# Phase D hidden-activation buffers split and re-placed, with the first hidden load moved into the end of phase C

A Trainium2 kernel in raw Bass, reviewed for correctness before it was run.

## The reference

~~~python
import numpy as np
import jax
import jax.numpy as jnp
def _softmax(x, axis=-1):
    return jax.nn.softmax(x, axis=axis)
def _gelu(x):
    return jax.nn.gelu(x, approximate=True)
def _silu(x):
    return jax.nn.silu(x)
def _sigmoid(x):
    return jax.nn.sigmoid(x)
def _layernorm(x, axis=-1, eps=1e-05):
    m = jnp.mean(x, axis=axis, keepdims=True)
    v = jnp.var(x, axis=axis, keepdims=True)
    return (x - m) / jnp.sqrt(v + eps)
def _scatter_add(tgt, idx, src, axis=0):
    return tgt.at[idx].add(src)
def _segment_sum(src, seg, n):
    return jax.ops.segment_sum(src, seg, n)
kernel_name = 'mk_flamingo_gated_d1_seqx_r2_3d3e7c'
def setup_inputs(seed: int=0):
    np.random.seed(seed)
    _w = jnp.asarray
    def _rec_inputs():
        import jax
        import jax.numpy as jnp
        _rk = jax.random.key(seed)
        x = -0.0003929 + 0.9999 * jax.random.normal(jax.random.fold_in(_rk, 1), (8, 224, 1024), jnp.float32)
        _lenS = 224 - jax.random.randint(jax.random.fold_in(_rk, 7), (8,), 0, max(1, 224 // 4) + 1, jnp.int32)
        _lenS2 = 750 - jax.random.randint(jax.random.fold_in(_rk, 8), (8,), 0, max(1, 750 // 4) + 1, jnp.int32)
        _ctx_2048P = jax.random.normal(jax.random.fold_in(_rk, 11), (8, 16, 1024), jnp.float32)
        _ctx_2048c = jax.random.dirichlet(jax.random.fold_in(_rk, 511), 0.3 * jnp.ones((16,), jnp.float32), (8, 750))
        _ctx_2048t = jnp.einsum('bsk,bkd->bsd', _ctx_2048c, _ctx_2048P)
        _ctx_2048t = _ctx_2048t * jax.lax.rsqrt(jnp.mean(jnp.square(_ctx_2048t)) + 1e-12) * 0.953939
        ctx_2048 = -0.000514642 + 1.00011 * (_ctx_2048t + 0.3 * jax.random.normal(jax.random.fold_in(_rk, 611), (8, 750, 1024), jnp.float32))
        _g = jax.random.normal(jax.random.fold_in(_rk, 9001), (2, 1), jnp.float32)
        _g = jnp.sign(_g) * jnp.maximum(jnp.abs(_g), 1.0) + (_g == 0) * 1.0
        g_xattn = _g[0]
        g_ffn = _g[1]
        return (x, ctx_2048, g_xattn, g_ffn)
    x, ctx_2048, g_xattn, g_ffn = _rec_inputs()
    def _L0_xattn_setup():
        import jax, jax.numpy as jnp
        import numpy as np
        DIM = 1024
        NHEADS = 32
        HEAD_DIM = DIM // NHEADS
        EPS = 1e-06
        def _rmsnorm(t):
            return t * jax.lax.rsqrt(jnp.mean(t * t, axis=-1, keepdims=True) + EPS)
        key = jax.random.key(seed)
        kx, kc, kq, kk, kv = jax.random.split(key, 5)
        x = jax.random.normal(kx, (2, 2048, DIM), dtype=jnp.float32)
        context = jax.random.normal(kc, (2, 256, DIM), dtype=jnp.float32)
        std = 0.02
        Wq = jax.random.normal(kq, (DIM, DIM), dtype=jnp.float32) * std
        Wk = jax.random.normal(kk, (DIM, DIM), dtype=jnp.float32) * std
        Wv = jax.random.normal(kv, (DIM, DIM), dtype=jnp.float32) * std
        return {'x': x, 'context': context, 'Wq': Wq, 'Wk': Wk, 'Wv': Wv}
    _L0_xattn_all = _L0_xattn_setup()
    _L0_xattn_in = {k: v for k, v in _L0_xattn_all.items() if k in ('Wq', 'Wk', 'Wv')}
    del _L0_xattn_all
    def _L0_ffn_setup():
        import jax, jax.numpy as jnp
        import numpy as np
        EPS = 1e-08
        def _quantize(w):
            gamma = jnp.mean(jnp.abs(w))
            return jnp.clip(jnp.round(w / (gamma + EPS)), -1.0, 1.0)
        def _bitlinear(x, w):
            return jnp.matmul(x, _quantize(w).T)
        key = jax.random.key(seed)
        k1, k2, k3, k4 = jax.random.split(key, 4)
        d, h = (1024, 2816)
        x = jax.random.normal(k1, (4, 1024, d), dtype=jnp.float32)
        w1 = jax.random.normal(k2, (h, d), dtype=jnp.float32)
        w2 = jax.random.normal(k3, (h, d), dtype=jnp.float32)
        w3 = jax.random.normal(k4, (d, h), dtype=jnp.float32)
        return {'x': x, 'w1': w1, 'w2': w2, 'w3': w3}
    _L0_ffn_all = _L0_ffn_setup()
    _L0_ffn_in = {k: v for k, v in _L0_ffn_all.items() if k in ('w1', 'w2', 'w3')}
    del _L0_ffn_all
    return {'x': x, 'ctx_2048': ctx_2048, 'g_xattn': g_xattn, 'g_ffn': g_ffn, 'L0_xattn_Wq': _L0_xattn_in['Wq'], 'L0_xattn_Wk': _L0_xattn_in['Wk'], 'L0_xattn_Wv': _L0_xattn_in['Wv'], 'L0_ffn_w1': _L0_ffn_in['w1'], 'L0_ffn_w2': _L0_ffn_in['w2'], 'L0_ffn_w3': _L0_ffn_in['w3']}
def reference(x, ctx_2048, g_xattn, g_ffn, L0_xattn_Wq, L0_xattn_Wk, L0_xattn_Wv, L0_ffn_w1, L0_ffn_w2, L0_ffn_w3):
    import jax
    import jax.numpy as jnp
    def _L0_xattn_ref(x, context, Wq, Wk, Wv):
        import jax, jax.numpy as jnp
        import numpy as np
        DIM = 1024
        NHEADS = 32
        HEAD_DIM = DIM // NHEADS
        EPS = 1e-06
        def _rmsnorm(t):
            return t * jax.lax.rsqrt(jnp.mean(t * t, axis=-1, keepdims=True) + EPS)
        b, n, _ = x.shape
        m = context.shape[1]
        q = x @ Wq.T
        k_raw = context @ Wk.T
        v_raw = context @ Wv.T
        q = q.reshape(b, n, NHEADS, HEAD_DIM).transpose(0, 2, 1, 3)
        kv = jnp.concatenate([k_raw, v_raw], axis=-1)
        kv = kv.reshape(b, m, NHEADS, HEAD_DIM, 2)
        k = kv[..., 0].transpose(0, 2, 1, 3)
        v = kv[..., 1].transpose(0, 2, 1, 3)
        q = _rmsnorm(q)
        k = _rmsnorm(k)
        scale = HEAD_DIM ** (-0.5)
        scores = jnp.einsum('bhnd,bhmd->bhnm', q, k) * scale
        attn = jax.nn.softmax(scores, axis=-1)
        out = jnp.einsum('bhnm,bhmd->bhnd', attn, v)
        return out.transpose(0, 2, 1, 3).reshape(b, n, NHEADS * HEAD_DIM)
    def _L0_ffn_ref(x, w1, w2, w3):
        import jax, jax.numpy as jnp
        import numpy as np
        EPS = 1e-08
        def _quantize(w):
            gamma = jnp.mean(jnp.abs(w))
            return jnp.clip(jnp.round(w / (gamma + EPS)), -1.0, 1.0)
        def _bitlinear(x, w):
            return jnp.matmul(x, _quantize(w).T)
        x1 = _bitlinear(x, w1)
        x2 = _bitlinear(x, w2)
        hidden = jax.nn.sigmoid(x1) * x2
        return _bitlinear(hidden, w3)
    x = x + jnp.tanh(g_xattn[0]) * _L0_xattn_ref(_layernorm(x, axis=-1), ctx_2048, L0_xattn_Wq, L0_xattn_Wk, L0_xattn_Wv)
    x = x + jnp.tanh(g_ffn[0]) * _L0_ffn_ref(_layernorm(x, axis=-1), L0_ffn_w1, L0_ffn_w2, L0_ffn_w3)
    return x
_drawn_inputs = setup_inputs
def setup_inputs(seed=0):
    import zlib
    import numpy as np
    out = dict(_drawn_inputs(seed))
    spreads = {}
    factors = {}
    for name, (base, spread) in spreads.items():
        noise = np.random.default_rng([zlib.crc32(name.encode()), seed]).standard_normal(out[name].shape)
        drawn = base * np.exp(spread * noise) if base else spread * noise
        out[name] = jnp.asarray(drawn.astype(out[name].dtype))
    for name, factor in factors.items():
        out[name] = (out[name] * factor).astype(out[name].dtype)
    return out
~~~

## The kernel before

This version passed the check below.

Parts that the change does not touch are left out, as marked.

~~~python
from contextlib import ExitStack
import concourse.bass as bass
from concourse import mybir
ALU = mybir.AluOpType
ACT = mybir.ActivationFunctionType
AX_X = mybir.AxisListType.X
F32 = mybir.dt.float32
F32R = mybir.dt.float32r
F16 = mybir.dt.float16
BF16 = mybir.dt.bfloat16
P = 128
B, S, D = 8, 224, 1024
SK = 750
NH, DH = 32, 32
F = 2816
KC = D // P
TOK = B * S
NT = TOK // P
KT, KW = 6, 125
G, HG = 4, 8
GC = HG * DH
U = G * B
NQ = 4 * KT
VW = 3 * DH + 1
SHIFT = 5
LAG = 3
LNLAG = 3
QROWS = (P, S - P)
LT = 112
NL = TOK // LT
FJ = F // P
CH = ((0, 512), (512, 512), (1024, 512), (1536, 256))
MP = 2 * P
NM = TOK // MP
WPAIRS = 3 * FJ // 2
LN_EPS, RMS_EPS, Q_EPS = 1e-5, 1e-6, 1e-8
SCALE = float(DH) ** -0.5
ROOT = float(DH) ** 0.5
# ... lines 39 to 42 left out
def flamingo_kernel(nc, x_d, ctx_d, wq_d, wkv_d, wffn_d, gates_d, out_d):
    qst_d = nc.dram_tensor("q_stacks", [G, P, HG, TOK], F16, kind="Internal").ap()
    att_d = nc.dram_tensor("attention", [U, S, GC], F32, kind="Internal").ap()
    cn_d = nc.dram_tensor("x1_normalised", [TOK, 2, D], F16, kind="Internal").ap()
    x1_d = nc.dram_tensor("x_after_attention", [TOK, D], F32, kind="Internal").ap()
    hid_d = nc.dram_tensor("hidden", [P, FJ, 2, TOK], F16, kind="Internal").ap()
    top = ExitStack()
    def sem(name):
        return top.enter_context(nc.semaphore(name))
    def sb(scope, name, shape, dt):
        return scope.enter_context(nc.sbuf_tensor(name, shape, dt))
    with top:
        ident = sb(top, "ident", [P, P], F32)
        identh = sb(top, "identh", [P, P], F16)
        ones = sb(top, "ones", [P, P], F32)
        mhalf = sb(top, "mhalf", [P, 16], F32)
# ... lines 59 to 74 left out
        ps = top.enter_context(nc.psum_tensor("ps", [P, 8, 512], F32))
# ... lines 76 to 91 left out
        qhat = sb(pa, "qhat", [P, 16, DH], F32)
        qnat = sb(pa, "qnat", [P, 2, 16, 4, DH], F16)
        qTs = sb(pa, "qTs", [P, 2, 16, P], F16)
        bst = sb(pa, "bst", [P, 2, 6], F32)
        bag = sb(pa, "bag", [P, 2, 2], F32)
        vep = sb(pa, "vep", [P, 1], F32)
        xrs = sb(pa, "xrs", [P, 2, 1], F32)
        qss = sb(pa, "qss", [P, 16], F32)
        qms = sb(pa, "qms", [P, 16], F32)
        qrs = sb(pa, "qrs", [P, 16], F32)
        pa.close()
        pb = ExitStack()
        craw = sb(pb, "craw", [P, 3, KC, KW], F32)
        chi = sb(pb, "chi", [P, 2, KC, KW], F32R)
        clo = sb(pb, "clo", [P, 2, KC, KW], F32R)
        kst = sb(pb, "kst", [P, 2, HG, SK], F16)
        val = sb(pb, "val", [P, 2, KT, HG, VW], BF16)
        qT = sb(pb, "qT", [P, 2, HG, S], F16)
        pf = sb(pb, "pf", [P, 6, 2 * S], F32)
        phi = sb(pb, "phi", [P, 6, 2, S], F16)
        plo = sb(pb, "plo", [P, 6, 2, S], F16)
        ksq = sb(pb, "ksq", [P, HG, DH], F32)
        khat = sb(pb, "khat", [P, HG, DH], F32)
        knat = sb(pb, "knat", [P, 2, HG, 4, DH], F16)
        vres = sb(pb, "vres", [P, HG, DH], F32)
        kss = sb(pb, "kss", [P, HG], F32)
        kms = sb(pb, "kms", [P, HG], F32)
        krs = sb(pb, "krs", [P, HG], F32)
        gbuf = sb(pb, "gbuf", [P, 2, 2, D], F32)
        pb.close()
        ab.close()
        def ln_slot_memory(scope, n):
            return (sb(scope, f"cx{n}", [LT, D], F32), sb(scope, f"ca{n}", [LT, D], F32),
                    sb(scope, f"cn{n}", [LT, 2, D], F16))
        ln_mem = {2: ln_slot_memory(top, 2), 3: ln_slot_memory(top, 3)}
        early = ExitStack()
        ln_mem[1] = ln_slot_memory(early, 1)
        ln_mem[0] = ln_slot_memory(early, 0)
        early.close()
        w3q = sb(top, "w3q", [P, FJ, D], BF16)
        pc = ExitStack()
        xnTh = sb(pc, "xnTh", [P, KC, TOK], F16)
        xnTl = sb(pc, "xnTl", [P, KC, TOK], F16)
        stage = sb(pc, "stage", [LT, 4, 2, D], F16)
        wraw = sb(pc, "wraw", [P, 2, 3, D], F32)
        wneg = sb(pc, "wneg", [P, D], BF16)
        w12q = sb(pc, "w12q", [P, 2, 2, KC, P], BF16)
        sg = sb(pc, "sg", [P, 2, 512], F32)
        hf = sb(pc, "hf", [P, 2, 512], F32)
        hh = sb(pc, "hh", [P, 2, 2, 512], F16)
        pc.close()
        pd = ExitStack()
        hid = sb(pd, "hid", [P, 2, FJ, 2, MP], F16)
        x1b = sb(pd, "x1b", [P, 2, D], F32)
        ob = sb(pd, "ob", [P, 2, D], F32)
        pd.close()
        consts_ready = sem("consts_ready")
        gates_in = sem("gates_in"); tanh_ready = sem("tanh_ready")
        wq_in = [sem(f"wq_in{i}") for i in range(4)]
        wqhi_ready = sem("wqhi_ready"); wqlo_ready = sem("wqlo_ready")
        x_in = [sem(f"x_in{i}") for i in range(2)]
        mv_ready = sem("mv_ready"); vep_ready = sem("vep_ready")
        xrs_ready = sem("xrs_ready"); xn_ready = sem("xn_ready"); xT_ready = sem("xT_ready")
        xhi_ready = sem("xhi_ready"); xlo_ready = sem("xlo_ready")
        q_ready = sem("q_ready"); qsq_ready = sem("qsq_ready"); qss_ready = sem("qss_ready")
        qms_ready = sem("qms_ready"); qrs_ready = sem("qrs_ready"); qhat_ready = sem("qhat_ready")
        qhi_ready = sem("qhi_ready"); qlo_ready = sem("qlo_ready"); qT_ready = sem("qT_ready")
        qTa_ready = sem("qTa_ready"); qTb_ready = sem("qTb_ready")
        q_saved = [sem(f"q_saved{i}") for i in range(2)]
        wk_in = sem("wk_in"); wkhi_ready = sem("wkhi_ready"); wklo_ready = sem("wklo_ready")
        ctx_in = [sem(f"ctx_in{i}") for i in range(3)]
        q_in = [sem(f"q_in{i}") for i in range(2)]
        gw_in = [sem(f"gw_in{i}") for i in range(2)]
        chi_ready = sem("chi_ready"); clo_ready = sem("clo_ready"); kv_ready = sem("kv_ready")
        ksq_ready = sem("ksq_ready"); kss_ready = sem("kss_ready"); kms_ready = sem("kms_ready")
        krs_ready = sem("krs_ready"); khat_ready = sem("khat_ready"); khi_ready = sem("khi_ready")
        klo_ready = sem("klo_ready"); kT_ready = sem("kT_ready"); kst_ready = sem("kst_ready")
        v1_ready = sem("v1_ready"); vres_ready = sem("vres_ready"); v2_ready = sem("v2_ready")
        v3_ready = sem("v3_ready")
        s_ready = sem("s_ready"); p_ready = sem("p_ready"); phi_ready = sem("phi_ready")
        plo_ready = sem("plo_ready"); pv_done = sem("pv_done"); o_ready = sem("o_ready")
        pool_step = sem("pool_step"); att_ready = sem("att_ready")
        att_saved = [sem(f"att_saved{i}") for i in range(2)]
        gsum_ready = sem("gsum_ready"); gmat_ready = sem("gmat_ready")
        gall_ready = sem("gall_ready"); thr_step = sem("thr_step")
        lx_in = [sem(f"lx_in{i}") for i in range(4)]
        x1_ready = sem("x1_ready"); ln_saved = [sem(f"ln_saved{i}") for i in range(4)]
        stage_in = [sem(f"stage_in{i}") for i in range(4)]
        lmv_ready = sem("lmv_ready"); lve_ready = sem("lve_ready")
        lrs_ready = sem("lrs_ready"); cn_ready = sem("cn_ready"); cnh_ready = sem("cnh_ready")
        cnl_ready = sem("cnl_ready"); cnT_ready = sem("cnT_ready")
        xnTh_ready = sem("xnTh_ready"); xnTl_ready = sem("xnTl_ready")
        w_in = [sem(f"w_in{i}") for i in range(2)]
        wneg_ready = sem("wneg_ready"); wquant_ready = sem("wquant_ready")
        h_ready = sem("h_ready"); sg_ready = sem("sg_ready"); hf_ready = sem("hf_ready")
        hh_ready = sem("hh_ready"); hl_ready = sem("hl_ready")
        hid_saved = [sem(f"hid_saved{i}") for i in range(2)]
        hid_in = [sem(f"hid_in{i}") for i in range(2)]
        x1_in = [sem(f"x1_in{i}") for i in range(2)]
        y_ready = sem("y_ready"); ob_ready = sem("ob_ready")
        out_saved = [sem(f"out_saved{i}") for i in range(2)]
        def tiles_of_x(eng, step):
            for i in range(2):
                step(i, i, False)
            with eng.Fori(1, NT // 2 - 1) as pair:
                for s in range(2):
                    step(pair * 2 + s, s, False)
            for i in (NT - 2, NT - 1):
                step(i, i % 2, i)
        def units(eng, unit, group=None):
            if group:
                group(0)
            for u in range(4):
                unit(u, u % 2, min(u, 2), u, 0, False)
            with eng.Fori(2, B // 2) as pair:
                for s in range(2):
                    unit(pair * 2 + s, s, 2, pair * 2 + s, 0, False)
            with eng.Fori(1, G - 1) as g:
                if group:
                    group(g)
                with eng.Fori(0, B // 2) as pair:
                    for s in range(2):
                        unit(g * B + pair * 2 + s, s, 2, pair * 2 + s, g, False)
            if group:
                group(G - 1)
            for b in range(B):
                unit((G - 1) * B + b, b % 2, 2, b, G - 1, b >= LNLAG)
            unit(U, 0, U, None, None, False)
            unit(U + 1, 1, U + 1, None, None, False)
        def projects(k):
            return k < U
# ... lines 223 to 228 left out
        LN_FIRST = {10: 2, 11: 4, 12: 7, 13: 8}
        LN_SLOT = {10: 2, 11: 3, 12: 1, 13: 0, 14: 2, 15: 3}
# ... lines 231 to 240 left out
        X_TRANSPOSED = ((0, 1, 2, 3, 4), (5, 6, 7), (8, 9, 10), (11, 12), (13,), (14, 15), (), ())
        X_OUT = (range(0, 11), range(11, 13), range(13, 16), ())
# ... lines 243 to 251 left out
        def _(sp):
# ... lines 253 to 260 left out
            def save_q(h, i, c):
                sp.wait_ge(qTa_ready, h + 1)
                sp.wait_ge(qTb_ready, h + 1)
                for g in range(2):
                    sp.dma_start(qst_d[2 * c + g, :, :, bass.ds(i * P, P)],
                                 qTs[:, c, HG * g:HG * g + HG, :]).then_inc(q_saved[c], 16)
            def step_a(i, par, last):
                if not last:
                    sp.wait_ge(xn_ready, i + 1)
                    sp.dma_start(xraw[:, par, :], x_d[i + 2, :, :]).then_inc(x_in[par], 16)
# ... lines 271 to 291 left out
            def load_w(j, s):
                for m in range(3):
                    sp.dma_start(wraw[:, 1 - s, m, :], wffn_d[m * (FJ // 2) + j, :, s, :]).then_inc(w_in[s], 16)
            def ln_load(i):
                s, b = ln_slot(i), i // 2
# ... lines 297 to 314 left out
            def unit_b(u, par, k, b, g, ln):
                if projects(k):
                    for t in range(KT):
                        if k or t >= 3:
                            load_ctx(u * KT + t, (par * KT + t) % 3, b * KT + t)
                        if t == KT - 1:
                            if k >= 2:
                                sp.wait_ge(s_ready, (u - 1) * NQ)
                            sp.dma_start(qT[:, par, :, :],
                                         qst_d[g, :, :, bass.ds(b * S, S)]).then_inc(q_in[par], 16)
                        if t == 1 and k >= 2 and not (isinstance(u, int) and u == 2):
                            save_att(u - 3, 1 - par)
# ... lines 327 to 347 left out
                    sp.wait_ge(gsum_ready, 2 * WPAIRS)
                    sp.wait_ge(kst_ready, KT * U)
                    load_w(0, 0)
                    ln_save(10)
                    ln_save(11)
            def prefetch_w(g):
                sp.wait_ge(wklo_ready, KC * g)
                sp.dma_start(wkraw[:, :, :], wkv_d[g, :, :, :]).then_inc(wk_in, 16)
            unit_b(0, 0, 0, 0, 0, False)
            prefetch_w(1)
            for u in range(1, 4):
                unit_b(u, u % 2, min(u, 2), u, 0, False)
            with sp.Fori(2, B // 2) as pair:
                for s in range(2):
                    unit_b(pair * 2 + s, s, 2, pair * 2 + s, 0, False)
            with sp.Fori(1, G - 1) as g:
                for s in range(2):
                    unit_b(g * B + s, s, 2, s, g, False)
                prefetch_w(g + 1)
                with sp.Fori(1, B // 2) as pair:
                    for s in range(2):
                        unit_b(g * B + pair * 2 + s, s, 2, pair * 2 + s, g, False)
            for b in range(B):
                unit_b((G - 1) * B + b, b % 2, 2, b, G - 1, b >= LNLAG)
            unit_b(U, 0, U, None, None, False)
            unit_b(U + 1, 1, U + 1, None, None, False)
            phase_b_over(sp)
            def load_stage(i):
                s = ln_slot(i)
                sp.wait_ge(ln_saved[s], 32 * (ln_uses(i) + 1))
                wait(sp, cnT_ready, i - 3)
                sp.dma_start(stage[:, i % 4, :, :], cn_d[i * LT:i * LT + LT, :, :]).then_inc(stage_in[i % 4], 16)
            for i in range(4):
                load_stage(i)
            load_stage(4)
            save_att(U - 1, 1, (0,))
            ln_load(NL - 2)
            load_stage(5)
            load_stage(6)
            save_att(U - 1, 1, (1,))
            ln_load(NL - 1)
            load_stage(7)
            load_stage(8)
            ln_save(12)
            ln_save(13)
            for i in range(9, 12):
                load_stage(i)
            load_w(0, 1)
            ln_save(14)
            ln_save(15)
            for i in range(12, NL):
                load_stage(i)
            def save_hid(j, s):
                for c, (c0, n) in enumerate(CH):
                    sp.wait_ge(hl_ready, j * 4 + (c + 1))
                    sp.dma_start(hid_d[:, j, :, c0:c0 + n], hh[:, c % 2, :, 0:n]).then_inc(hid_saved[c % 2], 16)
            with sp.Fori(1, FJ // 2) as pair:
                for s in range(2):
                    sp.wait_ge(wquant_ready, pair * 6 + (3 * s - 3))
                    load_w(pair, s)
                    save_hid(pair * 2 + (s - 2), s)
            for s in range(2):
                save_hid(FJ - 2 + s, s)
            for s in range(2):
                sp.wait_ge(hid_saved[s], 32 * FJ)
            def load_hid(m, par):
                sp.dma_start(hid[:, par, :, :, :], hid_d[:, :, :, bass.ds(m * MP, MP)]).then_inc(hid_in[par], 16)
            def load_x1(m, tt):
                sp.dma_start(x1b[:, tt, :], x1_d[bass.ds(m * MP + tt * P, P), :]).then_inc(x1_in[tt], 16)
            def save_out(m, tt):
                sp.wait_ge(ob_ready, m * 2 + tt + 1)
                sp.dma_start(out_d[bass.ds(m * MP + tt * P, P), :], ob[:, tt, :]).then_inc(out_saved[tt], 16)
            load_hid(0, 0)
            load_hid(1, 1)
            for tt in range(2):
                load_x1(0, tt)
            def step_d(m, par, more_x1, more_hid):
                if more_hid:
                    sp.wait_ge(y_ready, m * 2 + 2)
                    load_hid(m + 2, par)
                for tt in range(2):
                    save_out(m, tt)
                    if more_x1:
                        load_x1(m + 1, tt)
            step_d(0, 0, True, True)
            with sp.Fori(0, 2) as pair:
                for s in range(2):
                    step_d(pair * 2 + (s + 1), 1 - s, True, True)
            step_d(NM - 2, 1, True, False)
            step_d(NM - 1, 0, False, False)
            for tt in range(2):
                sp.wait_ge(out_saved[tt], 16 * NM)
        @block.gpsimd
        def _(pool):
            pool.memset(ident[:, :], 0.0).then_inc(pool_step, 1)
            pool.memset(identh[:, :], 0.0).then_inc(pool_step, 1)
            pool.memset(ones[:, :], 1.0).then_inc(consts_ready, 1)
            pool.memset(mhalf[:, :], -0.5).then_inc(consts_ready, 1)
            pool.memset(mone[:, :], -1.0).then_inc(consts_ready, 1)
            pool.memset(lneps[:, :], LN_EPS).then_inc(consts_ready, 1)
            pool.memset(rmseps[:, :], DH * RMS_EPS).then_inc(consts_ready, 1)
            pool.wait_ge(pool_step, 2)
            for m in (ident, identh):
                pool.affine_select(out=m[:, :], in_=m[:, :], compare_op=ALU.not_equal, fill=1.0, base=0,
                                   pattern=[[-1, P]], channel_multiplier=1).then_inc(consts_ready, 1)
            pool.wait_ge(consts_ready, 7)
            def x_rstd(i, par):
                pool.wait_ge(mv_ready, i + 1)
                wait(pool, xrs_ready, i)
                pool.tensor_tensor(vep[:, :], bag[:, par, 1:2], lneps[:, :], ALU.add).then_inc(vep_ready, 1)
                pool.wait_ge(vep_ready, i + 1)
                wait(pool, xn_ready, i - 1)
                pool.tensor_tensor(xrs[:, par, :], vep[:, :], mhalf[:, 0:1], ALU.pow).then_inc(xrs_ready, 1)
            def q_rstd(h):
                pool.wait_ge(qss_ready, h + 1)
                wait(pool, qrs_ready, h)
                pool.tensor_tensor(qms[:, :], qss[:, :], rmseps[:, :], ALU.add).then_inc(qms_ready, 1)
                pool.wait_ge(qms_ready, h + 1)
                wait(pool, qhat_ready, h)
                pool.tensor_tensor(qrs[:, :], qms[:, :], mhalf[:, :], ALU.pow).then_inc(qrs_ready, 1)
            x_rstd(0, 0)
            x_rstd(1, 1)
            def step_a(i, par, last):
                q_rstd(2 * i)
                q_rstd(2 * i + 1)
                if not last:
                    x_rstd(i + 2, par)
            tiles_of_x(pool, step_a)
# ... lines 476 to 544 left out
        def _(act):
# ... lines 546 to 574 left out
            def half_out(h, i, c):
                act.wait_ge(qT_ready, h + 1)
                if not isinstance(i, int) or i > 0:
                    act.wait_ge(q_saved[c], i * 32)
                act.activation(qTs[:, c, 0:8, :], bank(4 + 2 * c, F16).rearrange("p (h n) -> p h n", n=P),
                               ACT.Copy).then_inc(qTa_ready, 1)
            def step_a(i, par, last):
                first = isinstance(i, int) and i == 0
                for c in range(2):
                    h = 2 * i + c
                    half(h, c)
                    if not first:
                        half_out(h - 2, i - 1, c)
                    if c == 0 and (not last or last == NT - 2):
                        x_high(i + 1, 1 - par)
                    if last:
                        n = 2 * (h - 2 * (NT - 2))
                        w_high(0, range(n, n + 2))
# ... lines 593 to 609 left out
            def unit_b(u, par, k, b, g, ln):
                for r in range(NQ):
# ... lines 612 to 655 left out
                    if attends(k, r, SHIFT + 1):
                        e = r - SHIFT - 1
                        R = (u - 1) * NQ + e
# ... lines 659 to 664 left out
                    if attends(k, r, SHIFT):
                        e = r - SHIFT
                        R = (u - 1) * NQ + e
# ... lines 668 to 679 left out
            def x_out(i):
                act.wait_ge(cnT_ready, i + 1)
                act.activation(xnTh[:, :, i * LT:i * LT + LT],
                               bank(4 + 2 * (i % 2), F16).rearrange("p (k n) -> p k n", n=P)[:, :, 0:LT],
                               ACT.Copy).then_inc(xnTh_ready, 1)
            def hidden(j, first):
                for c, (c0, n) in enumerate(CH):
                    m = j * 4 + c
                    if first:
                        for i in X_OUT[c]:
                            x_out(i)
                            if i in (4, 7):
                                ln_high(14 if i == 4 else 15)
                    act.wait_ge(h_ready, m + 1)
                    wait(act, hf_ready, m - 1)
                    act.activation(sg[:, c % 2, 0:n], bank(c % 2)[:, 0:n], ACT.Sigmoid).then_inc(sg_ready, 1)
                    act.wait_ge(hf_ready, m + 1)
                    if not (first and c < 2):
                        act.wait_ge(hid_saved[c % 2], j * 32 + 16 * (c // 2))
                    act.activation(hh[:, c % 2, 0, 0:n], hf[:, c % 2, 0:n], ACT.Copy).then_inc(hh_ready, 1)
            hidden(0, True)
            with act.Fori(1, FJ) as j:
                hidden(j, False)
        @block.vector
        def _(dve):
# ... lines 705 to 750 left out
            def half_out(h, i, c):
                dve.wait_ge(qT_ready, h + 1)
                if not isinstance(i, int) or i > 0:
                    dve.wait_ge(q_saved[c], i * 32)
                dve.tensor_copy(qTs[:, c, 8:16, :], bank(5 + 2 * c, F16).rearrange("p (h n) -> p h n", n=P)
                                ).then_inc(qTb_ready, 1)
            def step_a(i, par, last):
                first = isinstance(i, int) and i == 0
                for c in range(2):
# ... lines 760 to 763 left out
                    if not first:
                        half_out(h - 2, i - 1, c)
                    if c == 0 and (not last or last == NT - 2):
                        x_low(i + 1, 1 - par)
                    if last:
                        n = 2 * (h - 2 * (NT - 2))
                        w_low(0, range(n, n + 2))
                    if c == 1 and not last:
                        x_norm(i + 2, par)
                    half_norm(h, c)
                if not last:
                    x_norm2(i + 2, par)
            tiles_of_x(dve, step_a)
# ... lines 777 to 804 left out
            def quantise(j, pair, s, ms=range(3)):
                dve.wait_ge(w_in[s], pair * 48 + 48)
                for m in ms:
                    n = j * 3 + m
                    wait(dve, wquant_ready, n)
                    dve.tensor_scalar(wneg[:, :], wraw[:, 1 - s, m, :], thr[:, 2, m:m + 1], None, ALU.is_lt
                                      ).then_inc(wneg_ready, 1)
                    dve.wait_ge(wneg_ready, n + 1)
                    if m < 2:
                        if m == 0:
                            wait(dve, h_ready, (j - 1) * 4)
                        dst = w12q[:, s, m, :, :].rearrange("p k n -> p (k n)")
                    else:
# ... lines 818 to 821 left out
                    dve.scalar_tensor_tensor(out=dst, in0=wraw[:, 1 - s, m, :], scalar=thr[:, 1, m:m + 1],
                                             in1=wneg[:, :], op0=ALU.is_gt, op1=ALU.subtract
                                             ).then_inc(wquant_ready, 1)
            def weight_sums():
                dve.wait_ge(gsum_ready, 2 * WPAIRS)
# ... lines 827 to 836 left out
            def unit_b(u, par, k, b, g, ln):
                for r in range(NQ):
# ... lines 839 to 876 left out
                    if j == 2 and behind(k, t, 2):
                        tt = (t - 2) % KT
                        kp = par if t >= 2 else 1 - par
                        dve.wait_ge(kT_ready, Tb)
                        wait(dve, s_ready, (u - 1) * NQ if t >= 2 else (u - 2) * NQ)
                        dve.tensor_copy(kst[:, kp, :, tt * KW:tt * KW + KW],
                                        bank(2, F16).rearrange("p (h n) -> p h n", n=P)[:, :, 0:KW]
                                        ).then_inc(kst_ready, 1)
                    if j == 3 and behind(k, t, 1):
# ... lines 886 to 889 left out
                    if r in (7, 15) and k <= U:
                        a = r // 8
                        if a == 0:
                            dve.wait_ge(gw_in[par], (u - par) * 8 + 16)
                        dve.tensor_reduce(gsum[:, bass.ds(u * 2 + a, 1)], gbuf[:, par, a, :], AX_X, ALU.add,
                                          apply_absolute_value=True).then_inc(gsum_ready, 1)
                    if attends(k, r, SHIFT + 1):
# ... lines 897 to 910 left out
            def x_out(i):
                dve.wait_ge(cnT_ready, i + 1)
                dve.tensor_copy(xnTl[:, :, i * LT:i * LT + LT],
                                bank(5 + 2 * (i % 2), F16).rearrange("p (k n) -> p k n", n=P)[:, :, 0:LT]
                                ).then_inc(xnTl_ready, 1)
            def hidden(j, first):
# ... lines 917 to 941 left out
            hidden(0, True)
            with dve.Fori(1, FJ // 2) as pair:
                quantise(pair * 2, pair, 0)
                hidden(pair * 2 - 1, False)
                quantise(pair * 2 + 1, pair, 1)
                hidden(pair * 2, False)
            hidden(FJ - 1, False)
            def result(m, par, first):
                for tt in range(2):
                    dve.wait_ge(y_ready, m * 2 + tt + 1)
                    dve.wait_ge(x1_in[tt], m * 16 + 16)
                    if not first:
                        dve.wait_ge(out_saved[tt], m * 16)
                    b0 = 4 * par + 2 * tt
                    dve.scalar_tensor_tensor(out=ob[:, tt, :], in0=ps[:, b0:b0 + 2, :].rearrange("p b n -> p (b n)"),
                                             scalar=tanhs[:, 1:2], in1=x1b[:, tt, :], op0=ALU.mult,
                                             op1=ALU.add).then_inc(ob_ready, 1)
            result(0, 0, True)
            with dve.Fori(0, NM // 2) as pair:
                result(pair * 2 + 1, 1, False)
                result(pair * 2 + 2, 0, False)
        @block.tensor
        def _(pe):
# ... lines 965 to 983 left out
            def q_stack(h, c):
# ... lines 985 to 987 left out
                for n in range(16):
                    b = 4 + 2 * c + n // 8
                    mm = pe.transpose(bank(b, F16)[:, (n % 8) * P:(n % 8) * P + P],
                                      qnat[:, c, n, :, :].rearrange("p a d -> p (a d)"), identh[:, :])
                mm.then_inc(qT_ready, 1)
            x_transpose(0)
            def step_a(i, par, last):
                first = isinstance(i, int) and i == 0
                for c in range(2):
                    q_half(2 * i + c, i, par, c, first and c == 0)
                    if not first:
                        q_stack(2 * i - 2 + c, c)
                    if c == 0 and (not last or last == NT - 2):
                        x_transpose(i + 1)
            tiles_of_x(pe, step_a)
# ... lines 1003 to 1006 left out
            def unit_b(u, par, k, b, g, ln):
                for r in range(NQ):
                    t, j = r // 4, r % 4
                    T = u * KT + t
# ... lines 1011 to 1029 left out
                    if attends(k, r, SHIFT):
# ... lines 1031 to 1033 left out
                        R = (u - 1) * NQ + e
# ... lines 1035 to 1046 left out
                    if attends(k, r, SHIFT + LAG):
# ... lines 1048 to 1050 left out
                        R = (u - 1) * NQ + e
# ... lines 1052 to 1058 left out
                        for qt, nq in enumerate(QROWS):
                            c0 = 2 * VW * qt + VW * (hd % 2)
                            o = bank(6 + pair % 2)
                            for n in range(2):
                                kt = 2 * c + n
                                q = slice(P * qt, P * qt + nq)
                                mm = pe.matmul(o[0:nq, c0:c0 + VW], phi[0:KW, sl, n, q], val[0:KW, ap, kt, hd, :],
                                               start=(e % 6 == 0 and qt == 0 and n == 0), stop=False,
                                               skip_group_check=True)
                                mm = pe.matmul(o[0:nq, c0 + DH:c0 + VW], plo[0:KW, sl, n, q],
                                               val[0:KW, ap, kt, hd, DH:VW], start=False,
                                               stop=(e % 6 == 5 and n == 1), skip_group_check=True)
                        mm.then_inc(pv_done, 1)
                    if j == 1 and behind(k, t, 2):
# ... lines 1073 to 1075 left out
                        for h in range(HG):
                            mm = pe.transpose(bank(2, F16)[:, h * P:h * P + KW],
                                              knat[0:KW, pn, h, :, :].rearrange("p a d -> p (a d)"),
                                              identh[0:KW, 0:KW])
                        mm.then_inc(kT_ready, 1)
            units(pe, unit_b)
            phase_b_over(pe)
            def xn_transpose(i):
                pe.wait_ge(stage_in[i % 4], 16 * (i // 4 + 1))
                wait(pe, xnTh_ready, i - 1)
                wait(pe, xnTl_ready, i - 1)
                for part in range(2):
                    for kc in range(KC):
                        mm = pe.transpose(bank(4 + 2 * (i % 2) + part, F16)[:, kc * P:kc * P + LT],
                                          stage[:, i % 4, part, kc * P:kc * P + P], identh[0:LT, 0:LT])
                mm.then_inc(cnT_ready, 1)
            for i in X_TRANSPOSED[0]:
                xn_transpose(i)
            def hidden(j, s, first):
                if first:
                    pe.wait_ge(thr_step, 3)
                pe.wait_ge(wquant_ready, j * 3 + 2)
                for c, (c0, n) in enumerate(CH):
                    if first:
                        pe.wait_ge(xnTh_ready, -(-(c0 + n) // LT))
                        pe.wait_ge(xnTl_ready, -(-(c0 + n) // LT))
                    if not (first and c < 2):
                        pe.wait_ge(hf_ready, j * 4 + c - 1)
                    for m in range(2):
                        o = bank(2 * m + c % 2)[:, 0:n]
                        for kc in range(KC):
                            for part, xt in enumerate((xnTh, xnTl)):
                                mm = pe.matmul(o, w12q[:, s, m, kc, :], xt[:, kc, c0:c0 + n],
                                               start=(kc == 0 and part == 0), stop=(kc == KC - 1 and part == 1))
                        if first and m == 0:
                            for i in X_TRANSPOSED[2 * c + 1]:
                                xn_transpose(i)
                    mm.then_inc(h_ready, 1)
                    if first and c < 3:
                        for i in X_TRANSPOSED[2 * c + 2]:
                            xn_transpose(i)
            hidden(0, 0, True)
            hidden(1, 1, False)
            with pe.Fori(1, FJ // 2) as pair:
                for s in range(2):
                    hidden(pair * 2 + s, s, False)
            pe.wait_ge(wquant_ready, 3 * FJ)
            pe.wait_ge(hf_ready, 4 * FJ)
            def result(m, par, first):
                pe.wait_ge(hid_in[par], (m - par) * 8 + 16)
                for tt in range(2):
                    if not first:
                        pe.wait_ge(ob_ready, m * 2 + tt - 3)
                    for c in range(2):
                        for j in range(FJ):
                            for part in range(2):
                                mm = pe.matmul(bank(4 * par + 2 * tt + c),
                                               hid[:, par, j, part, P * tt:P * tt + P],
                                               w3q[:, j, 512 * c:512 * c + 512],
                                               start=(j == 0 and part == 0), stop=(j == FJ - 1 and part == 1))
                    mm.then_inc(y_ready, 1)
            result(0, 0, True)
            result(1, 1, True)
            result(2, 0, False)
            with pe.Fori(1, NM // 2) as pair:
                result(pair * 2 + 1, 1, False)
                result(pair * 2 + 2, 0, False)
def kernel(x, ctx_2048, g_xattn, g_ffn, L0_xattn_Wq, L0_xattn_Wk, L0_xattn_Wv, L0_ffn_w1, L0_ffn_w2, L0_ffn_w3):
    import numpy as np
    import concourse.bacc as bacc
    from concourse.bass_utils import run_bass_kernel_spmd
    def c(a):
        return np.ascontiguousarray(a)
    wkv = np.concatenate([np.asarray(L0_xattn_Wk), np.asarray(L0_xattn_Wv)], axis=0)
    wkv = wkv.reshape(G, GC, 2, KC, P).transpose(0, 4, 3, 2, 1).reshape(G, P, KC, 512)
    w12 = [np.asarray(w).reshape(FJ, P, KC, P).transpose(0, 3, 2, 1).reshape(FJ, P, D)
           for w in (L0_ffn_w1, L0_ffn_w2)]
    w3 = np.asarray(L0_ffn_w3).T.reshape(FJ, P, D)
    wffn = np.stack([*w12, w3]).reshape(WPAIRS, 2, P, D).transpose(0, 2, 1, 3)
    arrays = {
        "in_x": c(np.asarray(x).reshape(NT, P, D)),
        "in_ctx": c(np.asarray(ctx_2048).reshape(B * KT, KW, KC, P).transpose(0, 3, 2, 1)),
        "in_wq": c(np.asarray(L0_xattn_Wq).reshape(D, KC, P).transpose(2, 1, 0)),
        "in_wkv": c(wkv),
        "in_wffn": c(wffn),
        "in_gates": c(np.broadcast_to(np.concatenate([np.asarray(g_xattn), np.asarray(g_ffn)])[None, :], (P, 2))),
    }
    nc = bacc.Bacc("TRN2", target_bir_lowering=False, num_devices=1)
    args = [nc.dram_tensor(n, a.shape, F32, kind="ExternalInput").ap() for n, a in arrays.items()]
    out = nc.dram_tensor("out", (TOK, D), F32, kind="ExternalOutput").ap()
    flamingo_kernel(nc, *args, out)
    r = run_bass_kernel_spmd(nc, [arrays], core_ids=[0])
    return r.results[0]["out"].reshape(B, S, D)
~~~

## The change

The final matmul phase used to start its first load of hidden activations only after every hidden store had landed. The two halves of `hid` become separate tensors, and the half used first is placed over `stage` and the start of `wraw`, which are idle before phase C ends. The load of token block 0 can then be issued right after the last column-chunk-0 store, and it overlaps the last three chunks of hidden unit 21. The other half and `x1b` stay over `xnTh`/`xnTl` and are loaded at the old point.

~~~diff
--- before.py
+++ after.py
@@ -140,10 +140,12 @@
         hf = sb(pc, "hf", [P, 2, 512], F32)
         hh = sb(pc, "hh", [P, 2, 2, 512], F16)
         pc.close()
         pd = ExitStack()
-        hid = sb(pd, "hid", [P, 2, FJ, 2, MP], F16)
+        hid1 = sb(pd, "hid1", [P, FJ, 2, MP], F16)
         x1b = sb(pd, "x1b", [P, 2, D], F32)
+        sb(pd, "unused", [P, 2 * KC * TOK * 2 // 4 - FJ * MP - 2 * D], F32)
+        hid = (sb(pd, "hid0", [P, FJ, 2, MP], F16), hid1)
         ob = sb(pd, "ob", [P, 2, D], F32)
         pd.close()
         consts_ready = sem("consts_ready")
         gates_in = sem("gates_in"); tanh_ready = sem("tanh_ready")
@@ -396,29 +398,33 @@
             ln_save(14)
             ln_save(15)
             for i in range(12, NL):
                 load_stage(i)
-            def save_hid(j, s):
+            def load_hid(m, par):
+                sp.dma_start(hid[par][:, :, :, :], hid_d[:, :, :, bass.ds(m * MP, MP)]).then_inc(hid_in[par], 16)
+            def save_hid(j, s, last=False):
                 for c, (c0, n) in enumerate(CH):
+                    if last and c == 1:
+                        sp.wait_ge(hid_saved[0], 32 * FJ - 16)
+                        sp.wait_ge(wquant_ready, 3 * FJ)
+                        sp.wait_ge(h_ready, 4 * (FJ - 1))
+                        load_hid(0, 0)
                     sp.wait_ge(hl_ready, j * 4 + (c + 1))
                     sp.dma_start(hid_d[:, j, :, c0:c0 + n], hh[:, c % 2, :, 0:n]).then_inc(hid_saved[c % 2], 16)
             with sp.Fori(1, FJ // 2) as pair:
                 for s in range(2):
                     sp.wait_ge(wquant_ready, pair * 6 + (3 * s - 3))
                     load_w(pair, s)
                     save_hid(pair * 2 + (s - 2), s)
             for s in range(2):
-                save_hid(FJ - 2 + s, s)
+                save_hid(FJ - 2 + s, s, s == 1)
             for s in range(2):
                 sp.wait_ge(hid_saved[s], 32 * FJ)
-            def load_hid(m, par):
-                sp.dma_start(hid[:, par, :, :, :], hid_d[:, :, :, bass.ds(m * MP, MP)]).then_inc(hid_in[par], 16)
             def load_x1(m, tt):
                 sp.dma_start(x1b[:, tt, :], x1_d[bass.ds(m * MP + tt * P, P), :]).then_inc(x1_in[tt], 16)
             def save_out(m, tt):
                 sp.wait_ge(ob_ready, m * 2 + tt + 1)
                 sp.dma_start(out_d[bass.ds(m * MP + tt * P, P), :], ob[:, tt, :]).then_inc(out_saved[tt], 16)
-            load_hid(0, 0)
             load_hid(1, 1)
             for tt in range(2):
                 load_x1(0, tt)
             def step_d(m, par, more_x1, more_hid):
@@ -1129,9 +1135,9 @@
                     for c in range(2):
                         for j in range(FJ):
                             for part in range(2):
                                 mm = pe.matmul(bank(4 * par + 2 * tt + c),
-                                               hid[:, par, j, part, P * tt:P * tt + P],
+                                               hid[par][:, j, part, P * tt:P * tt + P],
                                                w3q[:, j, 512 * c:512 * c + 512],
                                                start=(j == 0 and part == 0), stop=(j == FJ - 1 and part == 1))
                     mm.then_inc(y_ready, 1)
             result(0, 0, True)
~~~

## The check

The check is the build for the chip, then a run in the instruction-level simulator with its race detector on. The run must end, and the outputs must be finite and agree with the reference within bounds. The ways it can end:

A. it passes
B. a data race: two accesses to the same memory (SBUF, PSUM or DRAM) that nothing orders, a PSUM bank conflict among them
C. a semaphore race: a wait that different increments can meet, or an increment or clear that is not ordered with a wait and can change what the wait sees
D. deadlock or hang: instructions wait on each other for ever, whether the build finds the cycle, the simulator stops, or the run times out
E. NaN or inf turns up in an output or on the way
F. wrong values: finite, but they differ from the reference by more than the check allows
G. a read of memory that was never written or still holds another tile's data, or an access out of bounds
H. the build refuses the kernel: no space, an operand or instruction that the hardware rules do not allow, or a check of the builder such as low-precision accumulation
I. the chip stops the program with an error

## The review, before the run

The main risk is the early DMA into `hid0`, so the addresses come first.

**Layout, bytes per partition from the start of `pc`/`pd`.**
- In `pc`: `xnTh` 0–28672, `xnTl` to 57344, `stage` to 73728, `wraw` to 98304, `wneg` to 100352, `w12q` to 108544, then `sg`, `hf` and `hh` to 120832.
- In `pd`: `hid1` is 22·2·256·2 = 22528, and `x1b` ends at 30720.
- `unused` holds 14336 − 5632 − 2048 = 6656 floats, or 26624 bytes, and ends exactly at 57344.
- `hid0` is 57344–79872 and `ob` is 79872–88064. The total is below that of `pc`, so space is not a concern.

`hid0` therefore covers all of `stage` and the first 6144 bytes of `wraw`. It touches none of `xnTh`, `xnTl`, `w12q`, `sg`, `hf` or `hh`, which unit 21 still uses.

**`hid0` against `wraw`.** The last `load_w(10, 1)` precedes `save_hid(19)`. `sp.wait_ge(wquant_ready, 3 * FJ)` needs 66, which is 22 units times 3, the full count. Each quantisation first waits for its `w_in`. Both the DVE reads and the DMA writes are therefore behind that wait.

**`hid0` against `stage`.** All sixteen `xn_transpose` calls lie inside or before `hidden(0)`, and each waits on its `stage_in`. `sp.wait_ge(h_ready, 4 * (FJ - 1))` needs 84, far past the 4 that end unit 0, and PE completes in order. `stage` has only 112 partitions, so rows 112–127 may last have held phase B data. PE, DVE and, through their waits, ACT and Pool are past phase B by then.

**DRAM `hid_d`.** Block 0 reads columns 0–255, all inside chunk 0 (0–511). `hid_saved[0]` counts chunks 0 and 2. When `save_hid(21)` reaches c = 1, the issued total is 21·32 + 16 = 688, which equals `32 * FJ - 16`. The wait asks for everything issued, so no later store can fill the count for an unfinished one. The later stores write columns 512 and up. They interleave with the read in address but share no byte. The earlier version already had neighbouring chunk stores in flight together.

**Deadlock.** SP has already passed `hl_ready` 85, which implies `h_ready` of at least 85 and `wquant_ready` of 66. Only the DMA completion is really awaited. ACT's own wait for chunk 2 of unit 21 is also 688. No cycle exists.

**`hid1` and `x1b`.** They overwrite `xnTh` and the head of `xnTl`. Their loads still follow both `hid_saved` waits of 32·22 = 704. SP has by then passed `hl_ready` 88, so the last matmul on `xnTh`/`xnTl` is done.

**`ob` over `wraw`.** DVE writes `ob` only after `y_ready`. PE raises that after `pe.wait_ge(wquant_ready, 3 * FJ)`, so the reads of `wraw` and its DMAs are finished.

**Phase D counts.** `hid_in[0]` receives one 16 per even block. PE waits `(m - par) * 8 + 16`, giving 16, 32, 48 and 64. `load_hid(m + 2, par)` still waits for `y_ready` of `m * 2 + 2`. Counts are unchanged.

**Indexing and shapes.** `hid` is now a Python tuple. Every `par` is a Python integer, also inside the `Fori` bodies (`1 - s`, or constants 0 and 1). `hid[par][:, j, part, ...]` matches `[P, FJ, 2, MP]`. The load shape `[128, 22, 2, 256]` is unchanged.

**Initialisation and numerics.** `unused` is never read. The matmul order, dtypes and PSUM banks are unchanged, so the values are the same.

The place that deserves least trust is the early `load_hid(0, 0)`. It depends on the hand-computed padding, on three waits, and on the race detector resolving interleaved DRAM columns exactly. The arithmetic closes for each.

A 91%, B 4%, C 1%, D 1%, E 0.5%, F 1%, G 0.5%, H 1%, I 0%.

Forecast: A.

## The result

The version passed the check.

## Which parts matter

Each of these was run through the same check:

- the change without its part at lines 144 to 146 (from `hid = sb(pd, "hid", [P, 2, FJ, 2, MP], F16)`) of the kernel before: was refused by the build ("AssertionError: in_.size() = 1441792, out.size() = 22528 in_.shape = (128, 22, 2, 256), out.shape = (2, 22, 2, 256) /   line 251, in flamingo_kernel: @block.sync /   line 417, in _: save_hid(FJ - 2 + s, s, s == 1)")

## Why

The version holds because the early load into `hid0` is safe in three places: its SBUF address, the bytes it overwrites, and the DRAM it reads. The counts below come from the printed code. The passing run shows no race was reported, but it does not separate the guards from each other.

**Address.** In `pc`, `xnTh` and `xnTl` end at byte 57344 of each partition, `stage` ends at 73728 and `wraw` at 98304. In `pd`, `hid1` takes 22528 bytes, `x1b` ends at 30720, and `unused` adds 6656 floats (26624 bytes). So `hid0` spans 57344 to 79872, over `stage` and the first 6144 bytes of `wraw`.

That keeps it clear of `xnTh`, `xnTl` and `w12q`, which PE still reads for chunks 1 to 3 of unit 21, and of `sg`, `hf` and `hh`. Without the padding, `hid0` would span 30720 to 53248, wholly inside `xnTl`, and the DMA would write over operands of running matmuls (not run). Subtracting `FJ * 2 * MP` instead of `FJ * MP` would put its start at 34816, also inside `xnTl` (not run).

**`wraw` below `hid0`.** Those bytes belong to half 0, which `wraw[:, 1 - s, m, :]` uses for s = 1. Its last user is `quantise(pair * 2 + 1, pair, 1)` with pair = 10, that is unit 21. `sp.wait_ge(wquant_ready, 3 * FJ)` asks for 66, the full count of 22 units times 3, so every read is over. Each quantisation first waits on `w_in`, so the DMAs into `wraw` have landed too.

**`stage` below `hid0`.** All its transposes are issued by the end of `hidden(0, 0, True)`. `sp.wait_ge(h_ready, 4 * (FJ - 1))` asks for 84, well past the 4 that end unit 0.

**DRAM.** Block 0 reads columns 0 to 255, which lie in chunk 0. Chunks 0 and 2 share `hid_saved[0]`, 32 per unit. When unit 21 reaches c = 1, SP has issued 21·32 + 16 = 688, and `sp.wait_ge(hid_saved[0], 32 * FJ - 16)` asks for exactly 688. The wait asks for all that is issued, so one store's partial increments cannot stand in for another's.

Stores issued later write columns 512 and up. Stores still in flight on `hid_saved[1]` write chunks 1 and 3, also outside the block.

The position and the number belong together. At c = 0 only 672 would be issued, and SP would wait for a store it had yet to issue. A threshold of `32 * FJ` at c = 1 would wait for chunk 2, which SP issues later in the same loop. Both would hang (not run).

**The other half.** `load_hid(1, 1)` and `load_x1` overwrite `xnTh` and the head of `xnTl`. They still follow `sp.wait_ge(hid_saved[s], 32 * FJ)` for both semaphores, hence the last store of unit 21.

**Phase D.** `hid_in[0]` still gets four loads, giving 16, 32, 48 and 64 against PE's `(m - par) * 8 + 16`. Every `par` is a Python integer, so `hid[par]` picks a tensor when the kernel is built.

**What the runs do not settle.** The one partial run left out the declarations at lines 144 to 146, and the build refused it. With the old tensor, `hid[par]` takes a slice of the partition dimension, hence `out.shape = (2, 22, 2, 256)`. That shows only that the new indexing needs the new tuple. That refused build also lacked the padding; no run removes the padding alone or any of the three new waits. `hl_ready` at 85 may already imply the `h_ready` and `wquant_ready` waits, but the lines that raise it are left out. Any gain in time is not shown.

## On a chip

The early load reads DRAM that a recent store wrote, and the safety of that read on a chip rests on the full completion count, which the Trainium skill's page "DMA: Bandwidth & Descriptors" gives as the one sign that all data has landed. The wait at 688 is that full count by the code. Nothing shown includes a run on a chip, so neither the result nor any time saved there is measured.

## The review in hindsight

The forecast was right. Two sums decided it: "`unused` holds 14336 − 5632 − 2048 = 6656 floats, or 26624 bytes, and ends exactly at 57344", and the issued total "21·32 + 16 = 688, which equals `32 * FJ - 16`". The first keeps `hid0` off `xnTh` and `xnTl`. The second shows that the wait can neither pass early nor hang. Noting that the wait asks for everything issued also disposed of the semaphore-race suspicion, since two chunks share one semaphore.

One step rests on lines that are not printed: "SP has already passed `hl_ready` 85, which implies `h_ready` of at least 85 and `wquant_ready` of 66." The increment of `hl_ready` is left out, so the implication is likely but not visible. For `wquant_ready` the deadlock answer leans less on them: the last `load_w` is already issued, and DVE's printed order puts `quantise(pair * 2 + 1, pair, 1)` ahead of `hidden(pair * 2, False)` and `hidden(FJ - 1, False)`.

The review lists the three waits together as what the early load depends on, although by its own remark two of them may already be met when SP arrives. This does not affect the forecast.

## What to carry to other kernels

When a load is moved ahead of the end of a phase, lay out old and new buffers in bytes and name the last reader and writer of every byte the load covers; padding that places a buffer deserves the same count. Where the waiting engine alone issues several DMA stores on one semaphore, compare the wait with the total issued at that point in program order: above it the wait hangs, and below it, if a DMA that the wait counts and a later one are in flight together, one DMA's partial increments can stand in for another's, as the skill page on DMA describes. When one tensor becomes a tuple of tensors, change the declaration and every index together, since the run without the declaration was refused by the build.
